# A change to a kernel

A Trainium2 kernel in raw Bass. Each change is traced through the code before it is run; then its result is given, and at the end why.

## The inputs

From the reference program:

~~~python
kernel_name = 'mk_metaformer_d1_conv_nchw256_r4_3e5cf8'
_drawn_inputs = setup_inputs
def setup_inputs(seed: int=0):
    np.random.seed(seed)
    _w = jnp.asarray
    def _rec_inputs():
        import jax
        import jax.numpy as jnp
        _gk = jax.random.key(seed)
        x = -0.0002928 + 1 * jax.random.normal(jax.random.fold_in(_gk, 1), (4, 64, 16, 16), jnp.float32)
        return x
    x = _rec_inputs()
    def _L0_conv_setup():
        import jax, jax.numpy as jnp
        import numpy as np
        B, C, H, W = (4, 64, 16, 16)
        D = 16
        key = jax.random.key(seed)
        ks = jax.random.split(key, 7)
        s_in = 1.0 / np.sqrt(C)
        return {'x': jax.random.normal(ks[0], (B, C, H, W), dtype=jnp.float32), 'wq': jax.random.uniform(ks[1], (D, C), jnp.float32, -s_in, s_in), 'bq': jax.random.uniform(ks[2], (D,), jnp.float32, -s_in, s_in), 'wk': jax.random.uniform(ks[3], (D, C), jnp.float32, -s_in, s_in), 'bk': jax.random.uniform(ks[4], (D,), jnp.float32, -s_in, s_in), 'wv': jax.random.uniform(ks[5], (C, C), jnp.float32, -s_in, s_in), 'bv': jax.random.uniform(ks[6], (C,), jnp.float32, -s_in, s_in)}
    _L0_conv_all = _L0_conv_setup()
    _L0_conv_in = {k: v for k, v in _L0_conv_all.items() if k in ('wq', 'bq', 'wk', 'bk', 'wv', 'bv')}
    del _L0_conv_all
    def _L0_ffn_setup():
        import jax, jax.numpy as jnp
        import numpy as np
        TOP_K = 2
        LN_EPS = 1e-05
        key = jax.random.key(seed)
        ks = jax.random.split(key, 8)
        B, S, D, E, H = (16, 256, 64, 8, 256)
        x = jax.random.normal(ks[0], (B, S, D), dtype=jnp.float32)
        Wr = jax.random.normal(ks[1], (D, E), dtype=jnp.float32) * 0.1
        br = jnp.zeros((E,), dtype=jnp.float32)
        ln_g = jnp.ones((E, D), dtype=jnp.float32)
        ln_b = jnp.zeros((E, D), dtype=jnp.float32)
        W1 = jax.random.normal(ks[2], (E, D, H), dtype=jnp.float32) * (1.0 / np.sqrt(D))
        b1 = jnp.zeros((E, H), dtype=jnp.float32)
        W2 = jax.random.normal(ks[3], (E, H, D), dtype=jnp.float32) * (1.0 / np.sqrt(H))
        b2 = jnp.zeros((E, D), dtype=jnp.float32)
        return {'x': x, 'Wr': Wr, 'br': br, 'ln_g': ln_g, 'ln_b': ln_b, 'W1': W1, 'b1': b1, 'W2': W2, 'b2': b2}
    _L0_ffn_all = _L0_ffn_setup()
    _L0_ffn_in = {k: v for k, v in _L0_ffn_all.items() if k in ('Wr', 'br', 'ln_g', 'ln_b', 'W1', 'b1', 'W2', 'b2')}
    del _L0_ffn_all
    return {'x': x, 'L0_conv_wq': _L0_conv_in['wq'], 'L0_conv_bq': _L0_conv_in['bq'], 'L0_conv_wk': _L0_conv_in['wk'], 'L0_conv_bk': _L0_conv_in['bk'], 'L0_conv_wv': _L0_conv_in['wv'], 'L0_conv_bv': _L0_conv_in['bv'], 'L0_ffn_Wr': _L0_ffn_in['Wr'], 'L0_ffn_br': _L0_ffn_in['br'], 'L0_ffn_ln_g': _L0_ffn_in['ln_g'], 'L0_ffn_ln_b': _L0_ffn_in['ln_b'], 'L0_ffn_W1': _L0_ffn_in['W1'], 'L0_ffn_b1': _L0_ffn_in['b1'], 'L0_ffn_W2': _L0_ffn_in['W2'], 'L0_ffn_b2': _L0_ffn_in['b2']}
def setup_inputs(seed=0):
    import zlib
    import numpy as np
    out = dict(_drawn_inputs(seed))
    spreads = {'L0_ffn_br': (0.0, 0.1),
     'L0_ffn_ln_g': (1.0, 0.2),
     'L0_ffn_ln_b': (0.0, 0.1),
     'L0_ffn_b1': (0.0, 0.1),
     'L0_ffn_b2': (0.0, 0.1)}
    factors = {}
    for name, (base, spread) in spreads.items():
        noise = np.random.default_rng([zlib.crc32(name.encode()), seed]).standard_normal(out[name].shape)
        drawn = base * np.exp(spread * noise) if base else spread * noise
        out[name] = jnp.asarray(drawn.astype(out[name].dtype))
    for name, factor in factors.items():
        out[name] = (out[name] * factor).astype(out[name].dtype)
    return out
~~~

## The kernel

This version passes the check below.

~~~python
from contextlib import ExitStack
import concourse.bass as bass
from concourse import mybir
F32 = mybir.dt.float32
F16 = mybir.dt.float16
U32 = mybir.dt.uint32
ALU = mybir.AluOpType
ACT = mybir.ActivationFunctionType
AX_X = mybir.AxisListType.X
P = 128
IMAGES, C, PIX = 4, 64, 256
D = 16
E, HID = 8, 256
HALVES = 2
IMG = IMAGES // HALVES
TOK = IMG * PIX
TILES = TOK // P
PT = PIX // P
J = HID // P
UNITS = E * J
CA = C + 1
EPS_C, EPS_T = 1e-6, 1e-5
SX = 2.0 ** 8
SW = 2.0 ** 8
SG = 2.0 ** -8
RING = 4
FFN_LOADS = 9
LAG = 3
def cast_on_act(g):
    return g % 4 != 3
def sub_on_pool(g):
    return g % 2 == 1
def count(which, g):
    return sum(1 for i in range(g + 1) if which(i))
def build_block(nc, x, wq, bq, wk, bk, wv, bv, wr, br, ln_g, ln_b, w1, b1, w2, b2, out):
    with ExitStack() as ctx:
        def sb(name, shape, dt=F32):
            return ctx.enter_context(nc.sbuf_tensor(name, shape, dt))
        def sem(name):
            return ctx.enter_context(nc.semaphore(name))
        banks = ctx.enter_context(nc.psum_tensor("banks", [P, 8, 512], F32))
        BK = [[banks[:, 4 * h + i, :] for i in range(4)] for h in range(HALVES)]
        ps_xT = [BK[h][0][:, 0:TILES * C].rearrange("p (t c) -> p t c", t=TILES) for h in range(HALVES)]
        ps_xn = [BK[h][1] for h in range(HALVES)]
        ps_G = [BK[h][2] for h in range(HALVES)]
        ps_V = [BK[h][3][:, 0:TILES * C].rearrange("p (t c) -> p t c", t=TILES) for h in range(HALVES)]
        ps_S = [[BK[h][i].rearrange("p (t m) -> p t m", t=PT) for i in range(IMG)] for h in range(HALVES)]
        ps_PT = [[BK[h][2 + i] for i in range(IMG)] for h in range(HALVES)]
        ps_O = [BK[h][0].rearrange("p (t c) -> p t c", t=TILES) for h in range(HALVES)]
        ps_F = [BK[h][1] for h in range(HALVES)]
        ps_L = [BK[h][2][:, 0:TILES * E].rearrange("p (t e) -> p t e", t=TILES) for h in range(HALVES)]
        ps_wT = [BK[h][3] for h in range(HALVES)]
        ps_B2 = [BK[h][2][:, 0:TILES * C].rearrange("p (t c) -> p t c", t=TILES) for h in range(HALVES)]
        ps_z = [BK[0][0], BK[0][1]]
        ps_y = [BK[0][2 + i].rearrange("p (t c) -> p t c", t=TILES) for i in range(2)]
        ps_out = [BK[1][h] for h in range(HALVES)]
        ps_AT = BK[0][2][0:CA, 0:CA]
        ps_WvT = BK[0][3][0:CA, 0:C]
        ps_gb = BK[1][3][:, 0:2 * E]
        ps_b1 = BK[1][3][:, 0:2 * UNITS].rearrange("p (k j e) -> p k j e", k=2, j=J)
        X = sb("X", [C, IMAGES, PIX])
        WqA = sb("WqA", [D, CA])
        WkA = sb("WkA", [D, CA])
        WvA = sb("WvA", [C, CA])
        WrF = sb("WrF", [P, E])
        WrS = sb("WrS", [P, E], F16)
        brB = sb("brB", [P, E])
        GB = sb("GB", [2 * E, P])
        gT = sb("gT", [P, 2 * E])
        b1R = sb("b1R", [E, HID])
        b1C = sb("b1C", [P, 2, J, E])
        b1S = sb("b1S", [P, J, E])
        b2F = sb("b2F", [E, C])
        b2S = sb("b2S", [E, C])
        W1F = sb("W1F", [P, E, HID])
        W1G = sb("W1G", [P, E, HID])
        W1S = sb("W1S", [P, E, J, P], F16)
        W2F = sb("W2F", [P, E, J, C])
        W2S = sb("W2S", [P, E, J, 2, C], F16)
        ident = sb("ident", [P, P])
        iota = sb("iota", [P, E])
        half = sb("half", [P, 2 * TILES])
        AT = sb("AT", [CA, CA])
        WvT = sb("WvT", [CA, C])
        def both(name, shape, dt=F32):
            return [sb(f"{name}{h}", shape, dt) for h in range(HALVES)]
        xT = both("xT", [P, TILES, C])
        st = both("st", [P, TILES, 6])
        mv = both("mv", [P, TILES, 2])
        base1 = both("base1", [P, TILES])
        rs1 = both("rs1", [P, TILES])
        XnT = both("XnT", [P, TILES, CA])
        XN = both("XN", [CA, TOK])
        GS = both("GS", [CA, TOK])
        VT = both("VT", [P, TILES, CA])
        nmax = both("nmax", [P, TILES])
        PR = both("PR", [P, TILES, PIX])
        PTs = both("PTs", [P, IMG, PT, PIX])
        rsum = both("rsum", [P, TILES])
        T = both("T", [P, TILES, C])
        st2 = both("st2", [P, TILES, 6])
        mv2 = both("mv2", [P, TILES, 2])
        base2 = both("base2", [P, 2, TILES])
        rs2 = both("rs2", [P, 2, TILES])
        rs2s = both("rs2s", [P, TILES])
        X2 = both("X2", [P, TILES, 2, C])
        XH = both("XH", [P, TOK], F16)
        XL = both("XL", [P, TOK], F16)
        inv2 = both("inv2", [P, TILES])
        ratio = both("ratio", [P, TILES])
        LG = both("LG", [P, TILES, E])
        top = both("top", [P, TILES, 8])
        topi = both("topi", [P, TILES, 8], U32)
        topf = both("topf", [P, TILES, 2])
        gap = both("gap", [P, TILES])
        th = both("th", [P, TILES])
        wab = both("wab", [P, 2, TILES])
        hot = both("hot", [P, 2, TILES, E])
        gate = both("gate", [P, TILES, E])
        part = both("part", [P, 2, TILES, E])
        gateT = both("gateT", [E, TOK])
        acc = both("acc", [P, TILES, 2, C])
        fin = both("fin", [P, TILES, C])
        OUT = both("OUT", [C, TOK])
        H32 = sb("H32", [P, RING, TOK])
        HH = sb("HH", [P, RING, TOK], F16)
        HL = sb("HL", [P, RING, TOK], F16)
        x_in = [sem(f"x_in{h}") for h in range(HALVES)]
        qkv_in = sem("qkv_in")
        ffn_in = sem("ffn_in")
        w1_in = [sem(f"w1_in{e}") for e in range(E // 2)]
        w2_in = sem("w2_in")
        out_done = [sem(f"out_done{h}") for h in range(HALVES)]
        pool_step = sem("pool_step")
        consts_ready = sem("consts_ready")
        vec_step = sem("vec_step")
        AT_ps = sem("AT_ps")
        WvT_ps = sem("WvT_ps")
        AT_ready = sem("AT_ready")
        WvT_ready = sem("WvT_ready")
        gT_ps = sem("gT_ps")
        gT_ready = sem("gT_ready")
        b1_ps = sem("b1_ps")
        b1_ready = sem("b1_ready")
        b2_ready = sem("b2_ready")
        Wr_ready = sem("Wr_ready")
        W1_scaled = sem("W1_scaled")
        W1_hi = sem("W1_hi")
        W1_ready = sem("W1_ready")
        W2_hi = sem("W2_hi")
        W2_ready = sem("W2_ready")
        xT_ps = sem("xT_ps")
        var1_ready = sem("var1_ready")
        rs1_ready = sem("rs1_ready")
        xnT_ready = sem("xnT_ready")
        xT_copied = sem("xT_copied")
        xn_ps = sem("xn_ps")
        xn_ready = sem("xn_ready")
        G_ps = sem("G_ps")
        G_ready = sem("G_ready")
        V_ps = sem("V_ps")
        V_ready = sem("V_ready")
        S_ps = sem("S_ps")
        nmax_ready = sem("nmax_ready")
        prob_ready = sem("prob_ready")
        PT_ps = sem("PT_ps")
        PT_act = sem("PT_act")
        PT_dve = sem("PT_dve")
        O_ps = sem("O_ps")
        var2_ready = sem("var2_ready")
        rs2_ready = sem("rs2_ready")
        rs2b_ready = sem("rs2b_ready")
        x2_ready = sem("x2_ready")
        F_ps = sem("F_ps")
        XH_ready = sem("XH_ready")
        XL_ready = sem("XL_ready")
        L_ps = sem("L_ps")
        gap_ready = sem("gap_ready")
        th_ready = sem("th_ready")
        gate_ready = sem("gate_ready")
        wT_ps = sem("wT_ps")
        gateT_ready = sem("gateT_ready")
        B2_ps = sem("B2_ps")
        acc_ready = sem("acc_ready")
        z_ready = sem("z_ready")
        h32_ready = sem("h32_ready")
        hh_act = sem("hh_act")
        hh_dve = sem("hh_dve")
        hl_pool = sem("hl_pool")
        hl_dve = sem("hl_dve")
        layer2_done = sem("layer2_done")
        y_used = sem("y_used")
        fin_ready = sem("fin_ready")
        out_ps = sem("out_ps")
        out_ready = sem("out_ready")
        block = ctx.enter_context(nc.Block())
        def wait_hh(eng, g):
            if cast_on_act(g):
                eng.wait_ge(hh_act, count(cast_on_act, g))
            else:
                eng.wait_ge(hh_dve, g + 1 - count(cast_on_act, g))
        def wait_hl(eng, g):
            if sub_on_pool(g):
                eng.wait_ge(hl_pool, count(sub_on_pool, g))
            else:
                eng.wait_ge(hl_dve, g + 1 - count(sub_on_pool, g))
        @block.sync
        def _(sp):
            for h in range(HALVES):
                sp.dma_start(X[:, IMG * h:IMG * (h + 1), :],
                             x[IMG * h:IMG * (h + 1)].rearrange("b c y z -> c b (y z)")).then_inc(x_in[h], 16)
            sp.dma_start(WqA[:, 0:C], wq).then_inc(qkv_in, 16)
            sp.dma_start(WqA[:, C:CA], bq.rearrange("(d a) -> d a", a=1)).then_inc(qkv_in, 16)
            sp.dma_start(WkA[:, 0:C], wk).then_inc(qkv_in, 16)
            sp.dma_start(WkA[:, C:CA], bk.rearrange("(d a) -> d a", a=1)).then_inc(qkv_in, 16)
            sp.dma_start(WvA[:, 0:C], wv).then_inc(qkv_in, 16)
            sp.dma_start(WvA[:, C:CA], bv.rearrange("(d a) -> d a", a=1)).then_inc(qkv_in, 16)
            for k in range(2):
                sp.dma_start(GB[0:E, C * k:C * k + C], ln_g).then_inc(ffn_in, 16)
                sp.dma_start(GB[E:2 * E, C * k:C * k + C], ln_b).then_inc(ffn_in, 16)
                sp.dma_start(WrF[C * k:C * k + C, :], wr).then_inc(ffn_in, 16)
            sp.dma_start(b1R[:, :], b1).then_inc(ffn_in, 16)
            sp.dma_start(b2F[:, :], b2).then_inc(ffn_in, 16)
            sp.dma_start(brB[:, :], br.rearrange("(a e) -> a e", a=1).broadcast_to([P, E])).then_inc(ffn_in, 16)
            for q in range(E // 2):
                for k in range(2):
                    sp.dma_start(W1F[C * k:C * k + C, 2 * q:2 * q + 2, :],
                                 w1[2 * q:2 * q + 2].rearrange("e d h -> d e h")).then_inc(w1_in[q], 16)
                if q == 0:
                    sp.dma_start(W2F[:, :, :, :].rearrange("p e j d -> p e (j d)"),
                                 w2.rearrange("e (p j) d -> p e (j d)", j=J)).then_inc(w2_in, 16)
            for h in range(HALVES):
                sp.wait_ge(out_ready, h + 1)
                sp.dma_start(out[IMG * h:IMG * (h + 1)].rearrange("b c y z -> c b (y z)"),
                             OUT[h][:, :].rearrange("c (b n) -> c b n", b=IMG)).then_inc(out_done[h], 16)
            for h in range(HALVES):
                sp.wait_ge(out_done[h], 16)
        @block.gpsimd
        def _(pool):
            nc.gpsimd.memset(ident[:, :], 0.0).then_inc(pool_step, 1)
            pool.wait_ge(pool_step, 1)
            nc.gpsimd.affine_select(out=ident[:, :], in_=ident[:, :], compare_op=ALU.not_equal, fill=1.0,
                                    base=0, pattern=[[-1, P]], channel_multiplier=1)\
                .then_inc(consts_ready, 1)
            nc.gpsimd.memset(half[:, :], -0.5).then_inc(consts_ready, 1)
            for h in range(HALVES):
                last = nc.gpsimd.memset(XnT[h][:, :, C:CA], 1.0)
            last.then_inc(consts_ready, 1)
            for h in range(HALVES):
                nc.gpsimd.memset(VT[h][:, :, C:CA], 1.0)
                nc.gpsimd.memset(acc[h][:, :, 1, :], 0.0)
            for e in range(E):
                last = nc.gpsimd.memset(iota[:, e:e + 1], float(e))
            last.then_inc(consts_ready, 1)
            for h in range(HALVES):
                pool.wait_ge(var1_ready, h + 1)
                if h == 0:
                    pool.wait_ge(consts_ready, 2)
                nc.gpsimd.tensor_tensor(rs1[h][:, :], base1[h][:, :], half[:, 0:TILES], ALU.pow)\
                    .then_inc(rs1_ready, 1)
            def scale_w1(q):
                pool.wait_ge(w1_in[q], 32)
                if q == 0:
                    pool.wait_ge(gT_ready, 1)
                es = slice(2 * q, 2 * q + 2)
                nc.gpsimd.tensor_tensor(W1G[:, es, :], W1F[:, es, :],
                                        gT[:, es].unsqueeze(2).broadcast_to([P, 2, HID]),
                                        ALU.mult).then_inc(W1_scaled, 1)
            scale_w1(0)
            scale_w1(1)
            for h in range(HALVES):
                pool.wait_ge(var2_ready, h + 1)
                nc.gpsimd.tensor_tensor(rs2[h][:, 0, :], base2[h][:, 0, :], half[:, 0:TILES], ALU.pow)\
                    .then_inc(rs2_ready, 1)
                nc.gpsimd.tensor_tensor(rs2[h][:, 1, :], base2[h][:, 1, :], half[:, 0:TILES], ALU.pow)\
                    .then_inc(rs2b_ready, 1)
            scale_w1(2)
            scale_w1(3)
            for g in range(HALVES * UNITS):
                if sub_on_pool(g):
                    r = g % RING
                    pool.wait_ge(h32_ready, g + 1)
                    wait_hh(pool, g)
                    if g >= RING:
                        pool.wait_ge(layer2_done, g - RING + 1)
                    nc.gpsimd.tensor_tensor(HL[:, r, :], H32[:, r, :], HH[:, r, :], ALU.subtract)\
                        .then_inc(hl_pool, 1)
        @block.scalar
        def _(act):
            act.wait_ge(AT_ps, 1)
            nc.scalar.copy(AT[:, :], ps_AT).then_inc(AT_ready, 1)
            act.wait_ge(WvT_ps, 1)
            nc.scalar.copy(WvT[:, :], ps_WvT).then_inc(WvT_ready, 1)
            for h in range(HALVES):
                act.wait_ge(xn_ps, h + 1)
                nc.scalar.copy(XN[h][:, :], ps_xn[h][0:CA, :]).then_inc(xn_ready, 1)
                act.wait_ge(xnT_ready, h + 1)
                nc.scalar.copy(xT[h][:, :, :], ps_xT[h]).then_inc(xT_copied, 1)
            for h in range(HALVES):
                act.wait_ge(G_ps, h + 1)
                nc.scalar.copy(GS[h][:, :], ps_G[h][0:CA, :]).then_inc(G_ready, 1)
            for h in range(HALVES):
                for i in range(IMG):
                    act.wait_ge(nmax_ready, IMG * h + i + 1)
                    for t in range(PT):
                        k = PT * i + t
                        last = nc.scalar.activation(PR[h][:, k, :], ps_S[h][i][:, t, :], ACT.Exp,
                                                    bias=nmax[h][:, k:k + 1])
                    last.then_inc(prob_ready, 1)
            for h in range(HALVES):
                act.wait_ge(PT_ps, IMG * h + 1)
                nc.scalar.copy(PTs[h][:, 0, :, :], ps_PT[h][0].rearrange("p (t n) -> p t n", t=PT))\
                    .then_inc(PT_act, 1)
            def split_w1(q):
                act.wait_ge(W1_scaled, q + 1)
                for e in range(2 * q, 2 * q + 2):
                    last = nc.scalar.copy(W1S[:, e, :, :], W1G[:, e, :].rearrange("p (m j) -> p j m", j=J))
                last.then_inc(W1_hi, 1)
            split_w1(0)
            act.wait_ge(w2_in, 16)
            nc.scalar.mul(W2S[:, :, :, 0, :], W2F[:, :, :, :], SW).then_inc(W2_hi, 1)
            split_w1(1)
            for h in range(HALVES):
                act.wait_ge(F_ps, h + 1)
                nc.scalar.copy(XH[h][:, :], ps_F[h]).then_inc(XH_ready, 1)
            for h in range(HALVES):
                act.wait_ge(gap_ready, h + 1)
                nc.scalar.activation(th[h][:, :], gap[h][:, :], ACT.Tanh, scale=0.5).then_inc(th_ready, 1)
                act.wait_ge(wT_ps, h + 1)
                nc.scalar.copy(gateT[h][:, :], ps_wT[h][0:E, :]).then_inc(gateT_ready, 1)
            split_w1(2)
            split_w1(3)
            def output(h):
                act.wait_ge(out_ps, h + 1)
                nc.scalar.copy(OUT[h][:, :], ps_out[h][0:C, :]).then_inc(out_ready, 1)
            act.wait_ge(b1_ready, 1)
            for g in range(HALVES * UNITS):
                e, j = (g % UNITS) // J, g % J
                r = g % RING
                if g == UNITS + 8:
                    output(0)
                act.wait_ge(z_ready, g + 1)
                if g >= RING:
                    wait_hl(act, g - RING)
                    act.wait_ge(layer2_done, g - RING + 1)
                if cast_on_act(g):
                    nc.scalar.activation(HH[:, r, :], ps_z[g % 2], ACT.Gelu, bias=b1S[:, j, e:e + 1],
                                         scale=1.0 / (SX * SW)).then_inc(hh_act, 1)
                nc.scalar.activation(H32[:, r, :], ps_z[g % 2], ACT.Gelu, bias=b1S[:, j, e:e + 1],
                                     scale=1.0 / (SX * SW)).then_inc(h32_ready, 1)
            output(1)
        @block.vector
        def _(dve):
            chain = [0]
            def step(ins):
                chain[0] += 1
                ins.then_inc(vec_step, 1)
                dve.wait_ge(vec_step, chain[0])
            def stats(src, s6, m2):
                for t in range(TILES):
                    last = nc.vector.bn_stats(s6[:, t, :], src[:, t, :])
                step(last)
                for t in range(TILES):
                    last = nc.vector.bn_aggr(m2[:, t, :], s6[:, t, :])
                step(last)
            for h in range(HALVES):
                dve.wait_ge(xT_ps, h + 1)
                stats(ps_xT[h], st[h], mv[h])
                nc.vector.tensor_scalar(base1[h][:, :], mv[h][:, :, 1], EPS_C, None, ALU.add)\
                    .then_inc(var1_ready, 1)
            dve.wait_ge(gT_ps, 1)
            nc.vector.tensor_scalar(gT[:, 0:E], ps_gb[:, 0:E], SW, None, ALU.mult)
            nc.vector.tensor_copy(gT[:, E:2 * E], ps_gb[:, E:2 * E]).then_inc(gT_ready, 1)
            for h in range(HALVES):
                dve.wait_ge(rs1_ready, h + 1)
                if h == 0:
                    dve.wait_ge(consts_ready, 3)
                for t in range(TILES):
                    last = nc.vector.tensor_scalar(XnT[h][:, t, 0:C], ps_xT[h][:, t, :], mv[h][:, t, 0:1],
                                                   rs1[h][:, t:t + 1], ALU.subtract, ALU.mult)
                last.then_inc(xnT_ready, 1)
            dve.wait_ge(ffn_in, 16 * FFN_LOADS)
            step(nc.vector.tensor_scalar(WrS[:, :], WrF[:, :], SW, None, ALU.mult))
            nc.vector.scalar_tensor_tensor(out=WrS[C:P, :], in0=WrF[C:P, :], scalar=SW, in1=WrS[C:P, :],
                                           op0=ALU.mult, op1=ALU.subtract).then_inc(Wr_ready, 1)
            nc.vector.tensor_scalar(b2S[:, :], b2F[:, :], 1.0 / SG, None, ALU.mult).then_inc(b2_ready, 1)
            for h in range(HALVES):
                dve.wait_ge(V_ps, h + 1)
                if h == 0:
                    dve.wait_ge(consts_ready, 4)
                nc.vector.tensor_copy(VT[h][:, :, 0:C], ps_V[h]).then_inc(V_ready, 1)
            for h in range(HALVES):
                for i in range(IMG):
                    dve.wait_ge(S_ps, IMG * h + i + 1)
                    nc.vector.tensor_reduce(nmax[h][:, PT * i:PT * i + PT], ps_S[h][i], AX_X, ALU.max,
                                            negate=True).then_inc(nmax_ready, 1)
            for h in range(HALVES):
                dve.wait_ge(PT_ps, IMG * h + 2)
                nc.vector.tensor_copy(PTs[h][:, 1, :, :], ps_PT[h][1].rearrange("p (t n) -> p t n", t=PT))\
                    .then_inc(PT_dve, 1)
            def rest_w1(q):
                dve.wait_ge(W1_hi, q + 1)
                for e in range(2 * q, 2 * q + 2):
                    last = nc.vector.tensor_tensor(W1S[C:P, e, :, :],
                                                   W1G[C:P, e, :].rearrange("p (m j) -> p j m", j=J),
                                                   W1S[C:P, e, :, :], ALU.subtract)
                last.then_inc(W1_ready, 1)
            for h in range(HALVES):
                dve.wait_ge(O_ps, h + 1)
                step(nc.vector.reciprocal(rsum[h][:, :], ps_O[h][:, :, C]))
                dve.wait_ge(xT_copied, h + 1)
                for t in range(TILES):
                    last = nc.vector.scalar_tensor_tensor(out=T[h][:, t, :], in0=ps_O[h][:, t, 0:C],
                                                          scalar=rsum[h][:, t:t + 1], in1=xT[h][:, t, :],
                                                          op0=ALU.mult, op1=ALU.add)
                step(last)
                stats(T[h], st2[h], mv2[h])
                nc.vector.tensor_scalar(base2[h][:, 0, :], mv2[h][:, :, 1], 1.0 + EPS_T, EPS_T * EPS_T,
                                        ALU.mult, ALU.add)
                nc.vector.tensor_scalar(base2[h][:, 1, :], mv2[h][:, :, 1], EPS_T, None, ALU.add)\
                    .then_inc(var2_ready, 1)
            rest_w1(0)
            for h in range(HALVES):
                dve.wait_ge(rs2_ready, h + 1)
                step(nc.vector.tensor_scalar(rs2s[h][:, :], rs2[h][:, 0, :], SX, None, ALU.mult))
                for t in range(TILES):
                    last = nc.vector.tensor_scalar(X2[h][:, t, :, :],
                                                   T[h][:, t, :].unsqueeze(1).broadcast_to([P, 2, C]),
                                                   mv2[h][:, t, 0:1],
                                                   rs2s[h][:, t:t + 1], ALU.subtract, ALU.mult)
                last.then_inc(x2_ready, 1)
            dve.wait_ge(W2_hi, 1)
            nc.vector.scalar_tensor_tensor(out=W2S[:, :, :, 1, :].rearrange("p e j d -> p (e j) d"),
                                           in0=W2F[:, :, :, :].rearrange("p e j d -> p (e j) d"), scalar=SW,
                                           in1=W2S[:, :, :, 0, :].rearrange("p e j d -> p (e j) d"),
                                           op0=ALU.mult, op1=ALU.subtract).then_inc(W2_ready, 1)
            for h in range(HALVES):
                dve.wait_ge(XH_ready, h + 1)
                nc.vector.tensor_tensor(XL[h][:, :], ps_F[h], XH[h][:, :], ALU.subtract).then_inc(XL_ready, 1)
            rest_w1(1)
            dve.wait_ge(b1_ps, 1)
            step(nc.vector.tensor_copy(b1C[:, :, :, :], ps_b1))
            nc.vector.tensor_tensor(b1S[:, :, :], b1C[:, 0, :, :], b1C[:, 1, :, :], ALU.add).then_inc(b1_ready, 1)
            for h in range(HALVES):
                dve.wait_ge(rs2b_ready, h + 1)
                step(nc.vector.reciprocal(inv2[h][:, :], rs2s[h][:, :]))
                step(nc.vector.scalar_tensor_tensor(out=ratio[h][:, :], in0=rs2[h][:, 1, :], scalar=1.0 / SW,
                                                    in1=inv2[h][:, :], op0=ALU.mult, op1=ALU.mult))
                dve.wait_ge(L_ps, h + 1)
                for t in range(TILES):
                    last = nc.vector.scalar_tensor_tensor(out=LG[h][:, t, :], in0=ps_L[h][:, t, :],
                                                          scalar=ratio[h][:, t:t + 1], in1=brB[:, :],
                                                          op0=ALU.mult, op1=ALU.add)
                step(last)
                for t in range(TILES):
                    last = nc.vector.max(top[h][:, t, :], LG[h][:, t, :])
                step(last)
                nc.vector.tensor_tensor(gap[h][:, :], top[h][:, :, 0], top[h][:, :, 1], ALU.subtract)\
                    .then_inc(gap_ready, 1)
                for t in range(TILES):
                    last = nc.vector.max_index(topi[h][:, t, :], top[h][:, t, :], LG[h][:, t, :])
                step(last)
                step(nc.vector.tensor_copy(topf[h][:, :, :], topi[h][:, :, 0:2]))
                for k in range(2):
                    last = nc.vector.tensor_tensor(hot[h][:, k, :, :],
                                                   iota[:, :].unsqueeze(1).broadcast_to([P, TILES, E]),
                                                   topf[h][:, :, k:k + 1].broadcast_to([P, TILES, E]),
                                                   ALU.is_equal)
                dve.wait_ge(th_ready, h + 1)
                for k in range(2):
                    last = nc.vector.tensor_scalar(wab[h][:, k, :], th[h][:, :], (0.5 - k) * SG, 0.5 * SG,
                                                   ALU.mult, ALU.add)
                step(last)
                for k in range(2):
                    last = nc.vector.tensor_tensor(part[h][:, k, :, :], hot[h][:, k, :, :],
                                                   wab[h][:, k, :].unsqueeze(2).broadcast_to([P, TILES, E]),
                                                   ALU.mult)
                step(last)
                nc.vector.tensor_tensor(gate[h][:, :, :], part[h][:, 0, :, :], part[h][:, 1, :, :], ALU.add)\
                    .then_inc(gate_ready, 1)
            for h in range(HALVES):
                dve.wait_ge(B2_ps, h + 1)
                if h == 0:
                    dve.wait_ge(consts_ready, 4)
                nc.vector.tensor_tensor(acc[h][:, :, 0, :], T[h][:, :, :], ps_B2[h], ALU.add)\
                    .then_inc(acc_ready, 1)
            rest_w1(2)
            rest_w1(3)
            def gated_sum(s):
                h, e = s // E, s % E
                dve.wait_ge(layer2_done, J * (s + 1))
                if e > 0:
                    dve.wait_ge(y_used, s)
                else:
                    dve.wait_ge(acc_ready, h + 1)
                for t in range(TILES):
                    a = acc[h][:, t, :, :].rearrange("p k c -> p (k c)")
                    last = nc.vector.scalar_tensor_tensor(out=a, in0=ps_y[s % 2][:, t, :],
                                                          scalar=gate[h][:, t, e:e + 1], in1=a,
                                                          op0=ALU.mult, op1=ALU.add)
                last.then_inc(y_used, 1)
                if e == E - 1:
                    dve.wait_ge(y_used, s + 1)
                    nc.vector.tensor_tensor(fin[h][:, :, :], acc[h][:, :, 0, :], acc[h][:, :, 1, :], ALU.add)\
                        .then_inc(fin_ready, 1)
            for g in range(HALVES * UNITS):
                r = g % RING
                if not (cast_on_act(g) and sub_on_pool(g)):
                    dve.wait_ge(h32_ready, g + 1)
                if not cast_on_act(g):
                    nc.vector.tensor_copy(HH[:, r, :], H32[:, r, :]).then_inc(hh_dve, 1)
                if not sub_on_pool(g):
                    wait_hh(dve, g)
                    if g >= RING:
                        dve.wait_ge(layer2_done, g - RING + 1)
                    nc.vector.tensor_tensor(HL[:, r, :], H32[:, r, :], HH[:, r, :], ALU.subtract)\
                        .then_inc(hl_dve, 1)
                if g > LAG + 1 and (g - LAG) % J == J - 1:
                    gated_sum((g - LAG) // J - 1)
            for s in range((HALVES * UNITS - LAG) // J - 1, HALVES * E):
                gated_sum(s)
        @block.tensor
        def _(pe):
            pe.wait_ge(consts_ready, 1)
            for h in range(HALVES):
                pe.wait_ge(x_in[h], 16)
                for t in range(TILES):
                    last = nc.tensor.transpose(ps_xT[h][:, t, :], X[:, IMG * h + t // PT, P * (t % PT):P * (t % PT) + P],
                                               ident[0:C, 0:C])
                last.then_inc(xT_ps, 1)
            pe.wait_ge(qkv_in, 16 * 6)
            nc.tensor.matmul(ps_AT, WkA[:, :], WqA[:, :], start=True, stop=True).then_inc(AT_ps, 1)
            nc.tensor.transpose(ps_WvT, WvA[:, :], ident[0:C, 0:C]).then_inc(WvT_ps, 1)
            pe.wait_ge(ffn_in, 16 * FFN_LOADS)
            nc.tensor.transpose(ps_gb, GB[:, :], ident[0:2 * E, 0:2 * E]).then_inc(gT_ps, 1)
            for h in range(HALVES):
                pe.wait_ge(xnT_ready, h + 1)
                for t in range(TILES):
                    last = nc.tensor.transpose(ps_xn[h][0:CA, P * t:P * t + P], XnT[h][:, t, :], ident[:, :])
                last.then_inc(xn_ps, 1)
            pe.wait_ge(AT_ready, 1)
            pe.wait_ge(WvT_ready, 1)
            pe.wait_ge(gT_ready, 1)
            for h in range(HALVES):
                pe.wait_ge(xn_ready, h + 1)
                nc.tensor.matmul(ps_G[h][0:CA, :], AT[:, :], XN[h][:, :], start=True, stop=True).then_inc(G_ps, 1)
                for t in range(TILES):
                    last = nc.tensor.matmul(ps_V[h][:, t, :], XN[h][:, P * t:P * t + P], WvT[:, :],
                                            start=True, stop=True)
                last.then_inc(V_ps, 1)
            for h in range(HALVES):
                pe.wait_ge(G_ready, h + 1)
                pe.wait_ge(xT_copied, h + 1)
                for i in range(IMG):
                    for t in range(PT):
                        k = PT * i + t
                        last = nc.tensor.matmul(ps_S[h][i][:, t, :], XN[h][:, P * k:P * k + P],
                                                GS[h][:, PIX * i:PIX * i + PIX], start=True, stop=True)
                    last.then_inc(S_ps, 1)
            for h in range(HALVES):
                pe.wait_ge(V_ready, h + 1)
                for i in range(IMG):
                    pe.wait_ge(prob_ready, IMG * h + i + 1)
                    for t in range(PT):
                        for m in range(PT):
                            c = PIX * m + P * t
                            last = nc.tensor.transpose(ps_PT[h][i][:, c:c + P], PR[h][:, PT * i + t, P * m:P * m + P],
                                                       ident[:, :])
                    last.then_inc(PT_ps, 1)
            for h in range(HALVES):
                for i in range(IMG):
                    if i == 0:
                        pe.wait_ge(PT_act, h + 1)
                    else:
                        pe.wait_ge(PT_dve, h + 1)
                    for t in range(PT):
                        for m in range(PT):
                            last = nc.tensor.matmul(ps_O[h][:, PT * i + t, 0:CA], PTs[h][:, i, m, P * t:P * t + P],
                                                    VT[h][:, PT * i + m, :], start=(m == 0), stop=(m == PT - 1))
                last.then_inc(O_ps, 1)
            for h in range(HALVES):
                pe.wait_ge(x2_ready, h + 1)
                for t in range(TILES):
                    last = nc.tensor.transpose(ps_F[h][:, P * t:P * t + P],
                                               X2[h][:, t, :, :].rearrange("p k c -> p (k c)"), ident[:, :])
                last.then_inc(F_ps, 1)
            for q in range(E // 2):
                pe.wait_ge(w1_in[q], 32)
            for e in range(E):
                for j in range(J):
                    nc.tensor.matmul(ps_b1[:, 0, j, e:e + 1], W1F[0:C, e, :].rearrange("p (m j) -> p j m", j=J)[:, j, :],
                                     gT[0:C, E + e:E + e + 1], start=True, stop=True)
            for j in range(J):
                last = nc.tensor.transpose(ps_b1[:, 1, j, :], b1R[:, :].rearrange("e (m j) -> e j m", j=J)[:, j, :],
                                           ident[0:E, 0:E])
            last.then_inc(b1_ps, 1)
            for h in range(HALVES):
                pe.wait_ge(XL_ready, h + 1)
                if h == 0:
                    pe.wait_ge(Wr_ready, 1)
                for t in range(TILES):
                    nc.tensor.matmul(ps_L[h][:, t, :], XH[h][:, P * t:P * t + P], WrS[:, :], start=True, stop=False)
                    last = nc.tensor.matmul(ps_L[h][:, t, :], XL[h][:, P * t:P * t + P], WrS[:, :],
                                            start=False, stop=True)
                last.then_inc(L_ps, 1)
            pe.wait_ge(b1_ready, 1)
            for h in range(HALVES):
                pe.wait_ge(gate_ready, h + 1)
                for t in range(TILES):
                    last = nc.tensor.transpose(ps_wT[h][0:E, P * t:P * t + P], gate[h][:, t, :], ident[:, :])
                last.then_inc(wT_ps, 1)
            pe.wait_ge(b2_ready, 1)
            for h in range(HALVES):
                pe.wait_ge(gateT_ready, h + 1)
                for t in range(TILES):
                    last = nc.tensor.matmul(ps_B2[h][:, t, :], gateT[h][:, P * t:P * t + P], b2S[:, :],
                                            start=True, stop=True)
                last.then_inc(B2_ps, 1)
            def layer1(g):
                h, e, j = g // UNITS, (g % UNITS) // J, g % J
                pe.wait_ge(W1_ready, e // 2 + 1)
                if g >= 2:
                    pe.wait_ge(h32_ready, g - 1)
                nc.tensor.matmul(ps_z[g % 2], W1S[:, e, j, :], XH[h][:, :], start=True, stop=False)
                nc.tensor.matmul(ps_z[g % 2], W1S[:, e, j, :], XL[h][:, :], start=False, stop=True)\
                    .then_inc(z_ready, 1)
            def layer2(g):
                e, j, s = (g % UNITS) // J, g % J, g // J
                if j == 0 and s >= 2:
                    pe.wait_ge(y_used, s - 1)
                wait_hh(pe, g)
                wait_hl(pe, g)
                for t in range(TILES):
                    hh = HH[:, g % RING, P * t:P * t + P]
                    hl = HL[:, g % RING, P * t:P * t + P]
                    nc.tensor.matmul(ps_y[s % 2][:, t, :], hh, W2S[:, e, j, :, :],
                                     start=(j == 0 and t == 0), stop=False, skip_group_check=True)
                    last = nc.tensor.matmul(ps_y[s % 2][:, t, 0:C], hl, W2S[:, e, j, 0, :],
                                            start=False, stop=(j == J - 1), skip_group_check=True)
                last.then_inc(layer2_done, 1)
            def final(h):
                pe.wait_ge(fin_ready, h + 1)
                for t in range(TILES):
                    last = nc.tensor.transpose(ps_out[h][0:C, P * t:P * t + P], fin[h][:, t, :], ident[:, :])
                last.then_inc(out_ps, 1)
            pe.wait_ge(W2_ready, 1)
            pe.wait_ge(acc_ready, HALVES)
            for g in range(HALVES * UNITS + LAG):
                if g < HALVES * UNITS:
                    layer1(g)
                if g >= LAG:
                    layer2(g - LAG)
                if g == UNITS + LAG + 4:
                    final(0)
            final(1)
_INS = ['x', 'L0_conv_wq', 'L0_conv_bq', 'L0_conv_wk', 'L0_conv_bk', 'L0_conv_wv', 'L0_conv_bv',
        'L0_ffn_Wr', 'L0_ffn_br', 'L0_ffn_ln_g', 'L0_ffn_ln_b', 'L0_ffn_W1', 'L0_ffn_b1', 'L0_ffn_W2',
        'L0_ffn_b2']
_OUTS = [((4, 64, 16, 16), 'float32')]
def kernel(**inputs):
    import numpy as _np
    import concourse.bacc as _bacc
    from concourse import mybir as _mybir
    from concourse.bass_utils import run_bass_kernel_spmd as _run
    nc = _bacc.Bacc("TRN2", target_bir_lowering=False, num_devices=1)
    arrays, args = {}, []
    for name in _INS:
        a = _np.ascontiguousarray(inputs[name])
        arrays[f"in_{name}_dram"] = a
        args.append(nc.dram_tensor(f"in_{name}_dram", a.shape, _mybir.dt.from_np(a.dtype), kind="ExternalInput").ap())
    for i, (shape, dtype) in enumerate(_OUTS):
        dt = _mybir.dt.from_np(_np.dtype(dtype))
        args.append(nc.dram_tensor(f"out_{i}_dram", shape, dt, kind="ExternalOutput").ap())
    build_block(nc, *args)
    r = _run(nc, [arrays], core_ids=[0])
    got = tuple(r.results[0][f"out_{i}_dram"] for i in range(len(_OUTS)))
    return got[0]
~~~

## The check

Each version is built for the chip and then run in the instruction-level simulator with its race detector on. The run must end, and the outputs must be finite and agree with the reference within bounds. A version can fail by a data race, a semaphore race, a deadlock, NaN or inf, wrong values, a read of memory that it has not written, or a refusal by the build. The simulator fills memory that was never written with NaN and refuses most reads of bytes that still belong to an earlier tile.

## Change 1, to the kernel above

~~~diff
--- before.py
+++ after.py
@@ -23,13 +23,13 @@
 SX = 2.0 ** 8
 SW = 2.0 ** 8
 SG = 2.0 ** -8
-RING = 4
+RING = 8
 FFN_LOADS = 9
-LAG = 3
+LAG = 5
 def cast_on_act(g):
-    return g % 4 != 3
+    return g % 5 in (0, 2)
 def sub_on_pool(g):
-    return g % 2 == 1
+    return g % 3 == 1
 def count(which, g):
     return sum(1 for i in range(g + 1) if which(i))
 def build_block(nc, x, wq, bq, wk, bk, wv, bv, wr, br, ln_g, ln_b, w1, b1, w2, b2, out):
@@ -52,7 +52,7 @@
         ps_wT = [BK[h][3] for h in range(HALVES)]
         ps_B2 = [BK[h][2][:, 0:TILES * C].rearrange("p (t c) -> p t c", t=TILES) for h in range(HALVES)]
         ps_z = [BK[0][0], BK[0][1]]
-        ps_y = [BK[0][2 + i].rearrange("p (t c) -> p t c", t=TILES) for i in range(2)]
+        ps_y = [BK[0][2 + i][:, 0:TILES * C].rearrange("p (t c) -> p t c", t=TILES) for i in range(2)]
         ps_out = [BK[1][h] for h in range(HALVES)]
         ps_AT = BK[0][2][0:CA, 0:CA]
         ps_WvT = BK[0][3][0:CA, 0:C]
@@ -119,8 +119,8 @@
         gate = both("gate", [P, TILES, E])
         part = both("part", [P, 2, TILES, E])
         gateT = both("gateT", [E, TOK])
-        acc = both("acc", [P, TILES, 2, C])
-        fin = both("fin", [P, TILES, C])
+        acc = both("acc", [P, TILES, C])
+        gated = sb("gated", [P, 2, TILES, C])
         OUT = both("OUT", [C, TOK])
         H32 = sb("H32", [P, RING, TOK])
         HH = sb("HH", [P, RING, TOK], F16)
@@ -190,7 +190,7 @@
         hl_dve = sem("hl_dve")
         layer2_done = sem("layer2_done")
         y_used = sem("y_used")
-        fin_ready = sem("fin_ready")
+        summed = sem("summed")
         out_ps = sem("out_ps")
         out_ready = sem("out_ready")
         block = ctx.enter_context(nc.Block())
@@ -248,7 +248,6 @@
             last.then_inc(consts_ready, 1)
             for h in range(HALVES):
                 nc.gpsimd.memset(VT[h][:, :, C:CA], 1.0)
-                nc.gpsimd.memset(acc[h][:, :, 1, :], 0.0)
             for e in range(E):
                 last = nc.gpsimd.memset(iota[:, e:e + 1], float(e))
             last.then_inc(consts_ready, 1)
@@ -276,6 +275,15 @@
                     .then_inc(rs2b_ready, 1)
             scale_w1(2)
             scale_w1(3)
+            def sum_y(s):
+                h = s // E
+                pool.wait_ge(y_used, s + 1)
+                if s % E == 0:
+                    pool.wait_ge(acc_ready, h + 1)
+                else:
+                    pool.wait_ge(summed, s)
+                nc.gpsimd.tensor_tensor(acc[h][:, :, :], acc[h][:, :, :], gated[:, s % 2, :, :], ALU.add)\
+                    .then_inc(summed, 1)
             for g in range(HALVES * UNITS):
                 if sub_on_pool(g):
                     r = g % RING
@@ -285,6 +293,10 @@
                         pool.wait_ge(layer2_done, g - RING + 1)
                     nc.gpsimd.tensor_tensor(HL[:, r, :], H32[:, r, :], HH[:, r, :], ALU.subtract)\
                         .then_inc(hl_pool, 1)
+                if g > LAG + 1 and (g - LAG) % J == J - 1:
+                    sum_y((g - LAG) // J - 1)
+            for s in range((HALVES * UNITS - LAG) // J - 1, HALVES * E):
+                sum_y(s)
         @block.scalar
         def _(act):
             act.wait_ge(AT_ps, 1)
@@ -337,7 +349,7 @@
             for g in range(HALVES * UNITS):
                 e, j = (g % UNITS) // J, g % J
                 r = g % RING
-                if g == UNITS + 8:
+                if g == UNITS + LAG + 6:
                     output(0)
                 act.wait_ge(z_ready, g + 1)
                 if g >= RING:
@@ -480,29 +492,18 @@
                     .then_inc(gate_ready, 1)
             for h in range(HALVES):
                 dve.wait_ge(B2_ps, h + 1)
-                if h == 0:
-                    dve.wait_ge(consts_ready, 4)
-                nc.vector.tensor_tensor(acc[h][:, :, 0, :], T[h][:, :, :], ps_B2[h], ALU.add)\
+                nc.vector.tensor_tensor(acc[h][:, :, :], T[h][:, :, :], ps_B2[h], ALU.add)\
                     .then_inc(acc_ready, 1)
             rest_w1(2)
             rest_w1(3)
-            def gated_sum(s):
+            def gate_y(s):
                 h, e = s // E, s % E
                 dve.wait_ge(layer2_done, J * (s + 1))
-                if e > 0:
-                    dve.wait_ge(y_used, s)
-                else:
-                    dve.wait_ge(acc_ready, h + 1)
-                for t in range(TILES):
-                    a = acc[h][:, t, :, :].rearrange("p k c -> p (k c)")
-                    last = nc.vector.scalar_tensor_tensor(out=a, in0=ps_y[s % 2][:, t, :],
-                                                          scalar=gate[h][:, t, e:e + 1], in1=a,
-                                                          op0=ALU.mult, op1=ALU.add)
-                last.then_inc(y_used, 1)
-                if e == E - 1:
-                    dve.wait_ge(y_used, s + 1)
-                    nc.vector.tensor_tensor(fin[h][:, :, :], acc[h][:, :, 0, :], acc[h][:, :, 1, :], ALU.add)\
-                        .then_inc(fin_ready, 1)
+                if s >= 2:
+                    dve.wait_ge(summed, s - 1)
+                nc.vector.tensor_tensor(gated[:, s % 2, :, :], ps_y[s % 2],
+                                        gate[h][:, :, e:e + 1].broadcast_to([P, TILES, C]), ALU.mult)\
+                    .then_inc(y_used, 1)
             for g in range(HALVES * UNITS):
                 r = g % RING
                 if not (cast_on_act(g) and sub_on_pool(g)):
@@ -516,9 +517,9 @@
                     nc.vector.tensor_tensor(HL[:, r, :], H32[:, r, :], HH[:, r, :], ALU.subtract)\
                         .then_inc(hl_dve, 1)
                 if g > LAG + 1 and (g - LAG) % J == J - 1:
-                    gated_sum((g - LAG) // J - 1)
+                    gate_y((g - LAG) // J - 1)
             for s in range((HALVES * UNITS - LAG) // J - 1, HALVES * E):
-                gated_sum(s)
+                gate_y(s)
         @block.tensor
         def _(pe):
             pe.wait_ge(consts_ready, 1)
@@ -633,15 +634,17 @@
                 for t in range(TILES):
                     hh = HH[:, g % RING, P * t:P * t + P]
                     hl = HL[:, g % RING, P * t:P * t + P]
-                    nc.tensor.matmul(ps_y[s % 2][:, t, :], hh, W2S[:, e, j, :, :],
+                    nc.tensor.matmul(ps_y[s % 2][:, t, :], hh, W2S[:, e, j, 0, :],
                                      start=(j == 0 and t == 0), stop=False, skip_group_check=True)
-                    last = nc.tensor.matmul(ps_y[s % 2][:, t, 0:C], hl, W2S[:, e, j, 0, :],
+                    nc.tensor.matmul(ps_y[s % 2][:, t, :], hh, W2S[:, e, j, 1, :],
+                                     start=False, stop=False, skip_group_check=True)
+                    last = nc.tensor.matmul(ps_y[s % 2][:, t, :], hl, W2S[:, e, j, 0, :],
                                             start=False, stop=(j == J - 1), skip_group_check=True)
                 last.then_inc(layer2_done, 1)
             def final(h):
-                pe.wait_ge(fin_ready, h + 1)
-                for t in range(TILES):
-                    last = nc.tensor.transpose(ps_out[h][0:C, P * t:P * t + P], fin[h][:, t, :], ident[:, :])
+                pe.wait_ge(summed, E * (h + 1))
+                for t in range(TILES):
+                    last = nc.tensor.transpose(ps_out[h][0:C, P * t:P * t + P], acc[h][:, t, :], ident[:, :])
                 last.then_inc(out_ps, 1)
             pe.wait_ge(W2_ready, 1)
             pe.wait_ge(acc_ready, HALVES)
~~~

### Trace

1. The hunks, in the diff's order.
- Constants: `RING` 4→8, `LAG` 3→5, `cast_on_act` is g%5 in (0,2), `sub_on_pool` is g%3==1. These touch H32, HH, HL and the counts of hh_*/hl_*.
- `ps_y`: columns 0:256 of BK[0][2] and BK[0][3], shape [P,4,64].
- `acc` loses its axis of 2, `fin` goes, and `gated` [P,2,4,64] is added.
- `fin_ready` becomes `summed`.
- Pool: the acc memset is removed; `sum_y` is added in the unit loop and tail.
- ACT: `output(0)` moves from g==24 to g==27.
- DVE: acc initialisation is one [P,4,64] write and its consts wait goes. `gated_sum` becomes `gate_y`.
- PE: `layer2` has three 64-column matmuls per t. `final` waits on `summed` and transposes acc.

2. Space. H32 grows 8192→16384 bytes, HH and HL 4096→8192 each: +16384. `gated` adds 2048, `fin` frees 2048 and `acc` frees 2048. Net growth is 14336 bytes per partition. The weights and constants come to about 37 KiB, the paired buffers to about 55 KiB and the ring to 32 KiB, near 124 KiB in all. The Trainium skill's SBUF page gives about 208 KiB usable on this chip, so space closes.

3. Ring semaphores. J=2, UNITS=16, 32 units. The first units cast on ACT are 0,2,5,7,10; the Pool subtracts 1,4,7,10. For g=3, HH is on DVE: `wait_hh` asks hh_dve ≥ 4-2=2, and DVE copies are units 1,3. HL(3) is on DVE: hl_dve ≥ 4-1=3, from 0,2,3. For g=7, hh_act ≥ 4 (0,2,5,7) and hl_pool ≥ 3 (1,4,7). Each semaphore has one incrementing engine, and its owner takes units in ascending order.

4. Can a slot now change owner and lose an ordering? Formerly both periods divided RING; now slot 0 has HH(0) on ACT and HH(8) on DVE (8%5=3). HH(8) waits `h32_ready` 9. ACT produced that after `wait_hl(act, 0)` and `layer2_done` 1. HL(0) was itself after HH(0), so the old write, the subtraction's read and the PE reads are all finished.
The reverse is slot 4: HH(4) is on DVE (4%5=4), HH(12) on ACT. ACT waits HL(4) on the Pool, which waited `hh_dve` for unit 4 before reading, and `layer2_done` 5. The DVE copy's read of H32(4) is therefore over as well.
HL changes owner at slot 1: HL(1) Pool, HL(9) DVE. DVE waits `layer2_done` 2, and layer2(1) had waited `hl_pool`. No gap here.

5. The DVE guard skips `h32_ready` only when both predicates hold, such as g=7 and g=10. Then DVE neither copies nor subtracts. At g=5, cast on ACT and subtraction on DVE, the guard does wait. This closes.

6. `ps_z` reuse: layer1(g) waits `h32_ready` g-1, for unit g-2, the last user of that bank. On ACT the HH activation is before the H32 one, and the skill's PSUM page calls the ScalarE queue strict FIFO. The new casting pattern leaves that order alone.

7. Trips of `sum_y`/`gate_y`. The condition is g>6 with g-5 odd: g=8 gives s=3//2-1=0, g=10 gives 1, g=22 gives 7, g=30 gives 11. The tail starts at 27//2-1=12 and ends at 15. All sixteen s occur once, on both engines, at g=2s+8 inside the loop.

8. Does `gated` get overwritten early? gate_y(2) writes slot 0 after `summed` ≥ 1, which is sum_y(0). gate_y(15) waits 14, which is sum_y(13), the last reader of slot 1. Reads are after `y_used` s+1. Both directions close.

9. Does acc have its initial value? `sum_y(0)` waits `acc_ready` 1 and `sum_y(8)` waits 2. Others wait `summed` s, the completion of the preceding addition. sum_y(8) skips that wait but works on acc[1]; also y_used 9 came from gate_y(8), which waited summed 7. The memset dropped from acc covered only the vanished half. Its consts wait is not needed for iota: DVE already waited `consts_ready` 4 before VT. The Pool increments still number four.

10. Operands. `sum_y` uses SBUF only, so the Pool's lack of PSUM access is respected. `gate_y` has one PSUM tensor, ps_y, and one SBUF tensor, gate broadcast from [P,4,1] to [P,4,64]; its output is SBUF fp32. The VectorE limit of one PSUM tensor input holds. Was gate completed before this same-engine read? gate_ready leads to PE, wT_ps, gateT_ready and B2_ps, for which DVE waits before acc. It was.

11. PSUM accumulation. At j=0, t=0 the first matmul has start=True; the Trainium skill says on PSUM that this clears bits over the whole 2 KiB bank. At t=1..3 the high-weight matmul finds clear bits and overwrites, then the low-weight and hl matmuls add. At t=1 the columns are 64:128, disjoint from t=0. At j=1 all three add. The three terms hh·W2hi + hh·W2lo + hl·W2hi equal what the two halves used to sum to. The factor SW is undone by SG in gate.

12. ps_y reuse: layer2 of s=2, unit 4, waits `y_used` 1, gate_y(0). The first use of banks 2 and 3 is after `acc_ready` 2, which is downstream of ps_B2's and ps_wT[0]'s readers. Closed.

13. Deadlock, middle trip. PE iteration 21: layer1(21), then layer2(16), s=8, needing `y_used` 7 = gate_y(6) at DVE unit 20. That needs ACT unit 20, hence layer1(20), already issued; `layer2_done` 14, issued by iteration 18; and `summed` 5, sum_y(4) at Pool unit 16. Pool unit 16 needs gate_y(4) at DVE unit 16. All lie earlier.
ACT unit 21 needs HL(13) and `layer2_done` 14, also earlier. Startup: PE iteration 5 needs HH/HL(0), with ACT units 0..5 unhindered by the ring.

14. Output. final(0) is at PE iteration 16+5+4=25 and needs `summed` 8, sum_y(7) at Pool unit 22, fed by gate_y(7) at DVE unit 22 and `layer2_done` 16 (layer2(15) at iteration 20). ACT reaches unit 22 without output(0), which sits before unit 27. After final(0), `out_ps` 1 releases ACT. No cycle.

15. Tail. layer2(30), s=15, waits y_used 14 = gate_y(13), which waits summed 12 and layer2_done 28. Then gate_y(14), sum_y(14), gate_y(15) and sum_y(15) follow; final(1) waits `summed` 16 and output(1) follows. acc[0] is not rewritten by s≥8, so final(0)'s transposes are safe.

16. Weighing. No fault was found. The riskiest new access is the HH/HL slot whose owner changes; ACT's `wait_hl(act, g - RING)` with `layer2_done` g-RING+1 closes it. For `gated`, `dve.wait_ge(summed, s - 1)` closes the overwrite. The forecast is that the version passes.

Verdict before the run: it passes the check (chance of passing: 94 in 100).

### Result

The version passed the check.

## Why change 1 passed

A near version deadlocked:

~~~text
DeadlockException: Deadlock detected!
simulate(): machine quiescent with 7 timeline(s) still parked — deadlock:
  Core 0: ACT waits for PE, PE waits for DVE, DVE waits for ACT.
  Core 0: ACT is stuck at I-365 (TensorCopy, kernel.py:347): out_ps (Sem171) is 0 and must be >= 1. PE I-1347 (Matmult, kernel.py:647) would add 1, but comes 16 instructions after I-1330, where PE is stuck; 1 more instruction would add to it.
  Core 0: PE is stuck at I-1330 (EventSemaphore, just before kernel.py:637): y_used (Sem169) is 8 and must be >= 9. DVE I-722 (TensorTensor, kernel.py:504) would add 1, but comes 4 instructions after I-716, where DVE is stuck; 7 more instructions would add to it.
[cut]
~~~

From that version to this one:

~~~diff
--- before.py
+++ after.py
@@ -350,5 +350,5 @@
                 e, j = (g % UNITS) // J, g % J
                 r = g % RING
-                if g == UNITS + 8:
+                if g == UNITS + LAG + 6:
                     output(0)
                 act.wait_ge(z_ready, g + 1)
~~~

The easiest place to break was the position of `output(0)` on the ACT queue. PE iteration 25 runs layer2(20) before `final(0)`, since `final(0)` is at `UNITS + LAG + 4` = 25. For unit 20, s=10, so `pe.wait_ge(y_used, s - 1)` asks for 9. That increment comes from gate_y(8), which DVE issues at g=24, after waiting `h32_ready` 25, because unit 24 is neither cast on ACT nor subtracted on the Pool. ACT must therefore finish unit 24 before it waits on `out_ps`.

`if g == UNITS + LAG + 6` puts the wait before unit 27, so units 24 to 26 are not behind it. The near version kept `UNITS + 8` = 24. ACT stopped with `out_ps` 0, PE stopped with `y_used` 8 needing 9, and DVE waited for ACT. DVE's semaphore is cut from the message; likely it is `h32_ready` at 25.

In the kernel before the change, LAG was 3. `final(0)` came at iteration 23, and `y_used` 9 came from DVE's g=22, which needs nothing past ACT unit 22. The deciding rule is from the code: each engine issues its stream in order, so a wait placed ahead of work blocks that work. The message shows the cycle. The passing run settles nothing about the chip.

The trace in hindsight. The forecast was right. Step 14 decided the risky hunk but only partly: it showed `summed` 8 reaching `final(0)` and concluded "No cycle". It left out layer2(20), issued earlier in the same PE iteration 25, whose `y_used` 9 needs gate_y(8) at DVE's g=24 and so ACT unit 24. That link separates this version from the near one. Step 13 traced the same kind of chain, for layer2(16). Step 16 named the ring slots and `gated` as riskiest, not this wait. The pass settles in the simulator the ring ownership, `gated` reuse and accumulation doubts. No step rested on left-out lines.

To carry over. When a pipeline lag changes, recompute where each blocking output wait sits on its queue, and follow every wait the producer meets before it signals, including the layer matmuls of the same iteration, back to the blocked engine's units.
